# A change to a kernel

A Trainium2 kernel in raw Bass. Each change is traced through the code before it is run; then its result is given, and at the end why.

## The inputs

From the reference program:

~~~python
kernel_name = 'mk_vit_tower_cls_d1_tok_img768_r4_b27b77'
~~~

The reference program's inputs, by name, type and shape:

~~~text
x: float32 [64, 3, 224, 224]
cls_tok: float32 [1, 1, 192]
L0_tok_W_proj: float32 [192, 768]
L0_tok_b_proj: float32 [192]
L0_attn_wq: float32 [4, 192, 192]
L0_attn_wk: float32 [4, 192, 192]
L0_attn_wv: float32 [4, 192, 192]
L0_attn_wo: float32 [4, 192, 192]
L0_attn_w_gate: float32 [192, 768]
L0_attn_w_up: float32 [192, 768]
L0_ffn_gate_w: float32 [192, 4]
L0_ffn_gate_b: float32 [4]
L0_ffn_gate_center: float32 [4]
L0_ffn_w1: float32 [4, 192, 768]
L0_ffn_b1: float32 [4, 768]
L0_ffn_w2: float32 [4, 768, 192]
L0_ffn_b2: float32 [4, 192]
~~~

## The kernel

This version passes the check below. Parts that the changes do not touch are left out, as marked.

~~~python
from contextlib import ExitStack
import concourse.bass as bass
from concourse import mybir
F32 = mybir.dt.float32
F16 = mybir.dt.float16
ALU = mybir.AluOpType
ACT = mybir.ActivationFunctionType
AX_X = mybir.AxisListType.X
IMGS = 64
PAIR = 2
STEPS = IMGS // PAIR
TOK = 197
TP = PAIR * TOK
D = 192
KB = 96
DB = D // KB
PATCH = 768
PKT = PATCH // 128
E = 4
HD = 16
G = E * D // KB
HG = KB // HD
HU = HG // 2
VW = 2 * HD + 1
WIN = 64
HID = 768
HM = HID // 128
ROWS = (128, TOK - 128)
QW = (0, 128)
KW0 = (0, TOK - 2 * 69)
KWN = (128, 138)
UNITS = G * 8
WSCALE = 256.0
INV = 1.0 / WSCALE
DVE_SHIFTS = (3,)
MASKED = 61440.0
MASK_ID = 16384.0
LN_EPS = 1e-5
def tile_of(tt):
    half, img = tt // 2, tt % 2
    return half, img, TOK * img + 128 * half, ROWS[half]
def unit_of(u):
    return u // 8, u // 4 % 2, u // 2 % 2, u % 2
def vit_layer(nc, x_t, wp, tok_bias, wqkv, wo, wgu, gate_w, gate_bc, w1, b1, w2, b2, ident, mask_id,
              masks, head_mask, out):
    with ExitStack() as ctx:
        def sb(name, shape, dt=F32):
            return ctx.enter_context(nc.sbuf_tensor(name, shape, dt))
        def sem(name):
            return ctx.enter_context(nc.semaphore(name))
        wp_s = sb("wp_s", [128, 2, PKT, D], F16)
        wqkv_s = sb("wqkv_s", [128, 2, 3, 2, E * D], F16)
        wgu_s = sb("wgu_s", [128, 2, 2 * E, 2 * D], F16)
        w1_s = sb("w1_s", [128, 2, 2, E, HID], F16)
        w2_s = sb("w2_s", [128, 2, E, HM, D], F16)
        gate_s = sb("gate_s", [128, 2, 2, E], F16)
        b2_s = sb("b2_s", [E, 2, D], F16)
        b1_s = sb("b1_s", [128, E, HM])
        tok_bias_s = sb("tok_bias_s", [128, 2, D])
        gate_bc_s = sb("gate_bc_s", [128, 2, E])
        rank_s = sb("rank_s", [128, E])
        ident_s = sb("ident_s", [128, 128])
        mask_id_s = sb("mask_id_s", [128, 128], F16)
        masks_s = sb("masks_s", [128, HU * sum(KWN)], F16)
        head_mask_s = sb("head_mask_s", [KB, HG], F16)
        x_s = sb("x_s", [128, 2, PKT, TP], F16)
        h_next = sb("h_next", [128, 4, D])
        h = sb("h", [128, 4, D])
        z = sb("z", [128, 4, 256])
        zt1 = sb("zt1", [128, 3, TP], F16)
        zt2 = sb("zt2", [128, 3, TP], F16)
        stats = sb("stats", [128, 4, 6])
        mv = sb("mv", [128, 4, 2])
        veps = sb("veps", [128, 4])
        rstd = sb("rstd", [128, 4])
        power = sb("power", [128, 4])
        qt_f, kt_f = sb("qt_f", [128, 2 * G * TP], F16), sb("kt_f", [128, 2 * G * TP], F16)
        kmask_f = sb("kmask_f", [128, 4 * HG * TP], F16)
        v_f = sb("v_f", [128, PAIR * 3 * E * 12 * VW], F16)
        qt = qt_f[0:KB].rearrange("p (g s t) -> p g s t", s=2, g=G)
        kt = kt_f[0:KB].rearrange("p (g s t) -> p g s t", s=2, g=G)
        ot = qt_f[:].rearrange("p (e c t) -> p e c t", e=E, c=4)
        kmask = kmask_f[:].rearrange("p (b s h t) -> p b s h t", b=2, s=2, h=HG)
        v = v_f[:].rearrange("p (i n h c) -> p i n h c", i=PAIR, n=3, h=E * 12)
        XR, PR = 4, 3
        p_s = sb("p_s", [128, XR * HU * KWN[1]])
        sig = p_s[:, 0:4 * D].rearrange("p (t d) -> p t d", t=4)
        gated = p_s[:, 4 * D:8 * D].rearrange("p (t d) -> p t d", t=4)
        smin = sb("smin", [128, XR, HU])
        pt = sb("pt", [128, PR, 2, HU * KWN[1]], F16)
        o_raw = sb("o_raw", [128, 2, PAIR, HG, VW])
        o_rcp = sb("o_rcp", [128, 2, PAIR, HG, 1])
        o_e = sb("o_e", [128, 2, 4, 256])
        lg = sb("lg", [128, 4, E])
# ... lines 95 to 98 left out
        GR = 3
# ... lines 100 to 104 left out
        bank = [ctx.enter_context(nc.psum_tensor(f"bank{n}", [128, 512], F32)) for n in range(8)]
        const_in = sem("const_in")
        stage_in = sem("stage_in")
        x_in = sem("x_in")
        y_out = sem("y_out")
        split_hi = sem("split_hi")
        split_lo = sem("split_lo")
        merge_mm = sem("merge_mm")
        names = """patch_mm z1_ready z2_ready z1t_mm z1t_hi z1t_lo z2t_mm z2t_hi z2t_lo var_ready rstd_ready
            proj_mm proj_hi proj_lo v_dup k_masked scores_mm min_ready shifted p_ready pt_mm pt_hi pt_lo pv_mm
            o_copied o_summed o_rcp_ready o_twice o_ready ot_mm ot_hi ot_lo gu_mm sig_ready dve_own h_moved
            lg_mm onehot_ready oht_mm oht_ready b2_mm acc_ready hid_mm gel_ready ht_hi ht_lo ffn_mm
            x_hi x_lo""".split()
        S = {n: sem(n) for n in names}
        nums = sorted(s.num for s in S.values())
        assert nums == list(range(nums[0], nums[0] + len(nums)))
        per_turn = range(nums[0], nums[-1] + 1)
        stage_a = v_f[:].bitcast(F32)
        stage_b = kmask_f[:].bitcast(F32)
        merge_a = qt_f[0:KB].bitcast(F32)
        merge_b = kt_f[0:KB].bitcast(F32)
        wo_raw = merge_a[:, 0:DB * E * 256].rearrange("p (k e i) -> p k e i", k=DB, e=E)
        wgu_raw = merge_b[:, 0:G * 2 * D].rearrange("p (g n) -> p g n", g=G)
        def flat(t, part, rows):
            a = t[0:rows, part]
            n = len(a.shape)
            return a if n == 2 else a.rearrange({3: "p a b -> p (a b)", 4: "p a b c -> p (a b c)"}[n])
        half1 = E * HID
        n_qkv, n_w2, n_wp, n_gate = 3 * 2 * E * D, E * HM * D, PKT * D, 2 * E
        splits = [
            (stage_a, 0, n_qkv, 128, wqkv, lambda s: flat(wqkv_s, s, 128), WSCALE, 0),
            (stage_b, 0, half1, 128, w1[:, 0:half1], lambda s: flat(w1_s, s, 128)[:, 0:half1], WSCALE, 0),
            (stage_b, half1, n_wp, 128, wp, lambda s: flat(wp_s, s, 128), WSCALE, 0),
# ... lines 138 to 143 left out
        D_PASSES = ((0, 0, 0), (0, 0, 1), (1, 0, 0), (0, 1, 2), (1, 1, 2))
        def product(psum, passes):
            for n, (stat, mov) in enumerate(passes):
                mm = nc.tensor.matmul(psum, stat, mov, start=(n == 0), stop=(n == len(passes) - 1))
            return mm
        def patch_tile(tt):
            _, _, c0, rows = tile_of(tt)
            product(bank[tt][0:rows, 0:D], [(x_s[:, s, k, c0:c0 + rows], wp_s[:, m, k, :])
                                            for k in range(PKT) for s, m in ((0, 0), (0, 1), (1, 0))]
                    ).then_inc(S["patch_mm"], 1)
        def turn(pe, z, ready, b0, done):
            for tt in range(4):
                _, _, c0, rows = tile_of(tt)
                if ready:
                    pe.wait_ge(S[ready], tt + 1)
                for blk in range(2):
                    mm = nc.tensor.transpose(bank[b0 + blk][:, c0:c0 + rows],
                                             z[0:rows, tt, 128 * blk:128 * blk + 128], ident_s[0:rows, 0:rows])
            mm.then_inc(S[done], 1)
        def high_of(act, b0, target, done, his):
            act.wait_ge(S[done], 1)
            for blk in range(2):
                nc.scalar.copy(target[:, 2 * blk, :], bank[b0 + blk][:, 0:TP]).then_inc(S[his], 1)
        def low_of(dve, b0, target, his, los):
            dve.wait_ge(S[his], 1)
            nc.vector.tensor_tensor(target[:, 1, :], bank[b0][:, 0:TP], target[:, 0, :],
                                    ALU.subtract).then_inc(S[los], 1)
            dve.wait_ge(S[his], 2)
            nc.vector.tensor_tensor(target[64:128, 2, :], bank[b0 + 1][64:128, 0:TP], target[64:128, 2, :],
                                    ALU.subtract).then_inc(S[los], 1)
        class Chain:
            def __init__(self, dve):
                self.dve, self.n = dve, 0
            def __call__(self, ins):
                self.n += 1
                ins.then_inc(S["dve_own"], 1)
                self.dve.wait_ge(S["dve_own"], self.n)
        def moments(chain, src, tt):
            half, img, _, rows = tile_of(tt)
            chain(nc.vector.bn_stats(stats[0:rows, tt, :], src[0:rows, tt, :]))
            chain(nc.vector.bn_aggr(mv[0:rows, tt, :], stats[0:rows, tt, :]))
            if img == 1:
                nc.vector.tensor_scalar(veps[0:rows, 2 * half:2 * half + 2], mv[0:rows, tt - 1:tt + 1, 1],
                                        LN_EPS, None, ALU.add).then_inc(S["var_ready"], 1)
        def inverse_std(pool, times):
            for half in range(2):
                t0, rows = 2 * half, ROWS[half]
                pool.wait_ge(S["var_ready"], 2 * times + half + 1)
                nc.gpsimd.tensor_tensor(rstd[0:rows, t0:t0 + 2], veps[0:rows, t0:t0 + 2],
                                        power[0:rows, t0:t0 + 2], ALU.pow).then_inc(S["rstd_ready"], 1)
        def normalise(dve, times, src, z, ready, tt):
            half, _, _, rows = tile_of(tt)
            dve.wait_ge(S["rstd_ready"], 2 * times + half + 1)
            for z0, z_n, s0 in ((0, D, 0), (D, 64, 128)):
                ins = nc.vector.tensor_scalar(z[0:rows, tt, z0:z0 + z_n], src[0:rows, tt, s0:s0 + z_n],
                                              mv[0:rows, tt, 0:1], rstd[0:rows, tt:tt + 1], ALU.subtract,
                                              ALU.mult)
            ins.then_inc(S[ready], 1)
        def embed(dve, chain):
            for tt in range(4):
                half, _, _, rows = tile_of(tt)
                dve.wait_ge(S["patch_mm"], tt + 1)
                chain(nc.vector.scalar_tensor_tensor(out=h_next[0:rows, tt, :], in0=bank[tt][0:rows, 0:D],
                                                     scalar=INV, in1=tok_bias_s[0:rows, half, :],
                                                     op0=ALU.mult, op1=ALU.add))
                moments(chain, h_next, tt)
            for tt in range(4):
                normalise(dve, 0, h_next, z, "z1_ready", tt)
        def logits():
            for tt in range(4):
                _, _, c0, rows = tile_of(tt)
                mm = product(bank[6][0:rows, E * tt:E * tt + E],
                             [(zt2[:, zi, c0:c0 + rows], gate_s[:, s, blk, :]) for s, blk, zi in D_PASSES])
            mm.then_inc(S["lg_mm"], 1)
        def choose(dve, chain):
            dve.wait_ge(S["lg_mm"], 1)
            for half in range(2):
# ... lines 221 to 235 left out
                nc.vector.tensor_scalar(onehot_inv[0:rows, t0:t0 + 2, :], oh, INV, None,
                                        ALU.mult).then_inc(S["onehot_ready"], 1)
        def turn_onehot(pe):
            pe.wait_ge(S["onehot_ready"], 2)
            for tt in range(4):
                _, _, c0, rows = tile_of(tt)
                mm = nc.tensor.transpose(bank[7][0:E, c0:c0 + rows], onehot[0:rows, tt, :],
                                         ident_s[0:rows, 0:rows])
            mm.then_inc(S["oht_mm"], 1)
        def copy_onehot(dve):
            dve.wait_ge(S["oht_mm"], 1)
            nc.vector.tensor_copy(oht[:], bank[7][0:E, 0:TP]).then_inc(S["oht_ready"], 1)
        def bias2(pe):
            pe.wait_ge(S["oht_ready"], 1)
            for tt in range(4):
                half, img, c0, rows = tile_of(tt)
                mm = product(bank[6 + half][0:rows, D * img:D * img + D],
                             [(oht[:, c0:c0 + rows], b2_s[:, s, :]) for s in range(2)])
                if img == 1:
                    mm.then_inc(S["b2_mm"], 1)
        def add_bias2(dve):
            for half in range(2):
                rows, t0 = ROWS[half], 2 * half
                dve.wait_ge(S["b2_mm"], half + 1)
                nc.vector.tensor_tensor(acc[0:rows, t0:t0 + 2, :], acc[0:rows, t0:t0 + 2, :],
                                        bank[6 + half][0:rows, 0:2 * D].rearrange("p (t d) -> p t d", t=2),
                                        ALU.add).then_inc(S["acc_ready"], 1)
        def hidden_mm(pe, e):
            for m in range(HM):
                a = HM * e + m
                if a >= 2:
                    pe.wait_ge(S["gel_ready"], a - 1)
                product(bank[5 + a % 2][:, 0:TP], [(w1_s[:, s, blk, e, 128 * m:128 * m + 128], zt2[:, zi, :])
                                                   for s, blk, zi in D_PASSES]).then_inc(S["hid_mm"], 1)
        def hidden_act(act, e):
            for m in range(HM):
                a = HM * e + m
                act.wait_ge(S["hid_mm"], a + 1)
                if a >= GR:
                    act.wait_ge(S["ht_lo"], a - GR + 1)
                nc.scalar.activation(gel[:, a % GR, :], bank[5 + a % 2][:, 0:TP], ACT.Gelu,
                                     bias=b1_s[:, e, m:m + 1], scale=INV).then_inc(S["gel_ready"], 1)
        def hidden_split(dve, e, in_loop):
            for m in range(HM):
                a = HM * e + m
                dve.wait_ge(S["gel_ready"], a + 1)
                if m == 0 and e == 0 and in_loop:
                    dve.wait_ge(S["x_lo"], 1)
                if m == 0 and e >= 1:
                    dve.wait_ge(S["ffn_mm"], 4 * e)
                nc.vector.tensor_copy(ht[:, 0, m, :], gel[:, a % GR, :]).then_inc(S["ht_hi"], 1)
                dve.wait_ge(S["ht_hi"], a + 1)
                nc.vector.tensor_tensor(ht[:, 1, m, :], gel[:, a % GR, :], ht[:, 0, m, :],
                                        ALU.subtract).then_inc(S["ht_lo"], 1)
        def expert_mm(pe, b):
            e, tt = b // 4, b % 4
            _, _, c0, rows = tile_of(tt)
            pe.wait_ge(S["ht_lo"], HM * (e + 1))
            pe.wait_ge(S["acc_ready"], 2 + b)
            product(bank[7][0:rows, 0:D], [(ht[:, s, m, c0:c0 + rows], w2_s[:, w, e, m, :])
                                           for m in range(HM) for s, w in ((0, 0), (0, 1), (1, 0))]
                    ).then_inc(S["ffn_mm"], 1)
        def add_expert(dve, b):
            e, tt = b // 4, b % 4
            rows = tile_of(tt)[3]
            dve.wait_ge(S["ffn_mm"], b + 1)
            dve.wait_ge(S["acc_ready"], 2 + b)
            nc.vector.scalar_tensor_tensor(out=acc[0:rows, tt, :], in0=bank[7][0:rows, 0:D],
                                           scalar=onehot_inv[0:rows, tt, e:e + 1], in1=acc[0:rows, tt, :],
                                           op0=ALU.mult, op1=ALU.add).then_inc(S["acc_ready"], 1)
        def store(sp, pair):
            for tt in range(4):
                half, img, _, rows = tile_of(tt)
                sp.wait_ge(S["acc_ready"], 2 + 4 * (E - 1) + tt + 1)
                sp.dma_start(out[pair, img, 128 * half:128 * half + rows, :],
                             acc[0:rows, tt, :]).then_inc(y_out, 16)
        with nc.Block() as block:
            @block.sync
            def _(sp):
                sp.dma_start(x_raw, x_t[0]).then_inc(x_in, 16)
                consts = [(ident_s, ident), (mask_id_s, mask_id), (masks_s, masks), (head_mask_s, head_mask),
                          (tok_bias_s, tok_bias), (b1_s, b1)]
                sp.dma_start(gate_bc_s[:], gate_bc).then_inc(y_out, 16)
                sp.dma_start(wo_raw, wo).then_inc(const_in, 16)
                sp.dma_start(wgu_raw, wgu).then_inc(const_in, 16)
                for n, (stage, c0, cols, rows, src, _, _, free) in enumerate(splits):
                    if free:
                        sp.wait_ge(split_lo, free)
                    sp.dma_start(stage[0:rows, c0:c0 + cols], src).then_inc(stage_in, 16)
                    sp.wait_ge(stage_in, 16 * (n + 1))
                for dst, src in consts:
                    sp.dma_start(dst[:], src).then_inc(const_in, 16)
                sp.wait_ge(const_in, 16 * (2 + len(consts)))
            @block.scalar
            def _(act):
                for n, (stage, c0, cols, rows, _, target, scale, _) in enumerate(splits):
                    act.wait_ge(stage_in, 16 * (n + 1))
                    nc.scalar.activation(target(0), stage[0:rows, c0:c0 + cols], ACT.Copy,
                                         scale=scale).then_inc(split_hi, 1)
                for g in range(2 * E):
                    act.wait_ge(merge_mm, g + 1)
                    nc.scalar.activation(wgu_s[:, 0, g, :], bank[g][:, 0:2 * D], ACT.Copy,
                                         scale=WSCALE).then_inc(split_hi, 1)
                act.wait_ge(x_in, 16)
                nc.scalar.copy(x_s[:, 0], x_raw).then_inc(split_hi, 1)
            @block.vector
            def _(dve):
                for n, (stage, c0, cols, rows, _, target, scale, _) in enumerate(splits):
                    dve.wait_ge(split_hi, n + 1)
                    nc.vector.scalar_tensor_tensor(out=target(1), in0=stage[0:rows, c0:c0 + cols],
                                                   scalar=scale, in1=target(0), op0=ALU.mult,
                                                   op1=ALU.subtract).then_inc(split_lo, 1)
                for g in range(2 * E):
                    dve.wait_ge(split_hi, len(splits) + g + 1)
                    nc.vector.scalar_tensor_tensor(out=wgu_s[:, 1, g, :], in0=bank[g][:, 0:2 * D],
                                                   scalar=WSCALE, in1=wgu_s[:, 0, g, :], op0=ALU.mult,
                                                   op1=ALU.subtract).then_inc(split_lo, 1)
                dve.wait_ge(split_hi, len(splits) + 2 * E + 1)
                nc.vector.tensor_tensor(x_s[:, 1], x_raw, x_s[:, 0], ALU.subtract).then_inc(split_lo, 1)
                dve.wait_ge(split_lo, 4)
                nc.vector.memset(v[:, :, :, :, 2 * HD:VW], 1.0)
                nc.vector.memset(power[:], -0.5)
                for e in range(E):
                    nc.vector.memset(rank_s[:, e:e + 1], float(E - e))
            @block.tensor
            def _(pe):
                pe.wait_ge(const_in, 16 * 2)
                for g in range(2 * E):
                    e, i0 = g // 2, g % 2 * 128
                    for k in range(DB):
                        mm = nc.tensor.matmul(bank[g][:, 0:2 * D], wo_raw[:, k, e, i0:i0 + 128],
                                              wgu_raw[:, e * DB + k, :], start=(k == 0), stop=(k == DB - 1))
                    mm.then_inc(merge_mm, 1)
        with nc.Block() as block:
            @block.sync
            def _(sp):
                sp.dma_start(x_raw, x_t[1]).then_inc(x_in, 16)
            @block.tensor
            def _(pe):
                for tt in range(4):
                    patch_tile(tt)
                turn(pe, z, "z1_ready", 4, "z1t_mm")
            @block.scalar
            def _(act):
                high_of(act, 4, zt1, "z1t_mm", "z1t_hi")
            @block.gpsimd
            def _(pool):
                inverse_std(pool, 0)
            @block.vector
            def _(dve):
                embed(dve, Chain(dve))
                low_of(dve, 4, zt1, "z1t_hi", "z1t_lo")
                dve.wait_ge(S["z1t_mm"], 1)
                nc.vector.memset(z[:], 0.0)
                nc.vector.memset(acc[:], 0.0)
        nc.all_engine_barrier(sems_to_clear=per_turn)
        proj = [("k", 0), ("q", 0)] + [("v", n) for n in range(8)]
        for g in range(1, G):
            proj += [("k", g), ("q", g)]
        v_first, PB = 2, 6
        AT_LOGITS, AT_CHOOSE, AT_ONEHOT, AT_BIAS2, AT_ADD2 = 4, 6, 12, 16, 19
        def proj_psum(n):
            kind, j = proj[n]
            if kind == "v":
                return bank[n % PB][0:ROWS[j // 4], 0:2 * D]
            return bank[n % PB][0:KB, 0:TP]
        def proj_target(n, part):
            kind, j = proj[n]
            if kind == "v":
                half, img, _, rows = tile_of(j // 2)
                return v[0:rows, img, 2 * half, 24 * (j % 2):24 * (j % 2) + 24, part * HD:part * HD + HD]
            return (kt if kind == "k" else qt)[:, j, part, :]
        def proj_src(n):
            p = proj_psum(n)
            return p.rearrange("p (h d) -> p h d", d=HD) if proj[n][0] == "v" else p
        def proj_scale(n):
            return -INV * HD ** -0.5 if proj[n][0] == "q" else INV
        def o_bank(rows):
            return bank[4][0:rows, 0:PAIR * HG * VW].rearrange("p (i h c) -> p i h c", i=PAIR, h=HG)
        def p_slot(u):
            c0 = u % XR * HU * KWN[1]
            return p_s[0:ROWS[unit_of(u)[1]], c0:c0 + HU * KWN[unit_of(u)[1]]]
        def split_heads(ap):
            return ap.rearrange("p (h k) -> p h k", h=HU)
        def shift_on_dve(u):
            return u % 4 in DVE_SHIFTS
        LAG_T, LAG_PV = 2, 3
        LAG_OC, LAG_OR = 4, 5
        OT_STEP = 28
        HID_STEP = 1
        OUT_STEPS = (4, 7, 10, 13)
        PIPE = 16 * (E - 1) + OT_STEP + 1
        def window_at(s, lag):
            u = s - lag
            return u // 4 if 0 <= u < UNITS and u % 4 == 3 else None
        def hidden_at(s):
            return s // 16 if s < UNITS and s % 16 == HID_STEP else None
        def output_at(s):
            return 4 * (s // 16) + OUT_STEPS.index(s % 16) if 0 <= s < UNITS and s % 16 in OUT_STEPS else None
        def turned_at(s):
            return (s - OT_STEP) // 16 if s >= OT_STEP and (s - OT_STEP) % 16 == 0 else None
        with nc.Fori(0, STEPS) as i:
            with nc.Block(no_gpsimd_drain=True) as block:
                @block.sync
                def _(sp):
                    for img in range(PAIR):
                        sp.wait_ge(S["proj_lo"], v_first + 2 * img + 2)
                        sp.dma_start(v[0:69, img, 1], v[KW0[1]:128, img, 0]).then_inc(S["v_dup"], 16)
                    sp.wait_ge(S["ffn_mm"], 4 * E)
                    sp.dma_start(x_raw, x_t[(i + 2) % STEPS]).then_inc(x_in, 16)
                    store(sp, (i + (STEPS - 1)) % STEPS)
                @block.tensor
                def _(pe):
                    turn(pe, z, None, 6, "z2t_mm")
                    for n, (kind, j) in enumerate(proj):
                        if n == AT_LOGITS:
                            pe.wait_ge(S["z2t_lo"], 2)
                            logits()
# ... lines 454 to 457 left out
                        if n >= PB:
                            pe.wait_ge(S["proj_lo"], n - PB + 1)
                        if kind == "v":
                            _, _, c0, rows = tile_of(j // 2)
                            w0 = 2 * D * (j % 2)
                            passes = [(zt1[:, zi, c0:c0 + rows], wqkv_s[:, s, 2, blk, w0:w0 + 2 * D])
                                      for s, blk, zi in D_PASSES]
                        else:
                            m = 0 if kind == "q" else 1
                            passes = [(wqkv_s[:, s, m, blk, KB * j:KB * j + KB], zt1[:, zi, :])
                                      for s, blk, zi in D_PASSES]
                        product(proj_psum(n), passes).then_inc(S["proj_mm"], 1)
                    def scores(u):
                        g, half, hh, img = unit_of(u)
                        q0, rows = TOK * img + QW[half], ROWS[half]
                        k0, kn = TOK * img + KW0[half], KWN[half]
                        if u % 8 == 0:
                            pe.wait_ge(S["k_masked"], 2 * (g + 1))
                        if u >= 2:
                            pe.wait_ge(S["p_ready"], u - 1)
                        ps = bank[u % 2][0:rows, 0:HU * kn]
                        m0 = half * HU * KWN[0]
                        product(ps, [(qt[:, g, s, q0:q0 + rows],
                                      kmask[0:KB, g % 2, m, HU * hh:HU * hh + HU, k0:k0 + kn])
                                     for s, m in ((0, 0), (0, 1), (1, 0))]
                                + [(mask_id_s[0:rows, 0:rows], masks_s[0:rows, m0:m0 + HU * kn])]
                                ).then_inc(S["scores_mm"], 1)
                    def turn_p(u):
                        _, half, _, _ = unit_of(u)
                        rows, kn, nk = ROWS[half], KWN[half], (128, 69)[half]
                        pe.wait_ge(S["p_ready"], u + 1)
                        if u >= 2:
                            pe.wait_ge(S["pt_lo"], u - 1)
                        for b in range(HU * kn // nk):
                            mm = nc.tensor.transpose(bank[2 + u % 2][0:nk, b * nk:b * nk + rows],
                                                     p_slot(u)[:, b * nk:b * nk + nk],
                                                     ident_s[0:rows, 0:rows])
                        mm.then_inc(S["pt_mm"], 1)
                    def times_v(u):
                        g, half, hh, img = unit_of(u)
                        w = u // 4
                        rows, nk = ROWS[half], (128, 69)[half]
                        pe.wait_ge(S["pt_lo"], u + 1)
                        if u == 4:
                            pe.wait_ge(S["v_dup"], 32)
                        if u % 4 == 0 and w >= 1:
                            pe.wait_ge(S["o_copied"], w)
                        for j in range(HU):
# ... lines 506 to 511 left out
                            mm = product(o_bank(rows)[:, img, HU * hh + j, :], passes)
                        mm.then_inc(S["pv_mm"], 1)
                    def turn_o(e):
                        pe.wait_ge(S["o_ready"], 4 * e + 4)
                        for blk in range(2):
                            for tt in range(4):
                                _, _, c0, rows = tile_of(tt)
                                mm = nc.tensor.transpose(bank[5 + blk][:, c0:c0 + rows],
                                                         o_e[0:rows, e % 2, tt, 128 * blk:128 * blk + 128],
                                                         ident_s[0:rows, 0:rows])
                            mm.then_inc(S["ot_mm"], 1)
                    pe.wait_ge(S["proj_lo"], len(proj))
                    pe.wait_ge(S["acc_ready"], 2)
                    for s in range(PIPE):
# ... lines 526 to 540 left out
                        if e is not None:
# ... lines 542 to 544 left out
                            turn_o(e)
                    pe.wait_ge(S["pt_lo"], UNITS)
                    for tt in range(4):
                        patch_tile(tt)
# ... lines 549 to 558 left out
                def _(act):
                    nc.scalar.copy(h[:, 0:2], h_next[:, 0:2])
                    nc.scalar.copy(h[0:ROWS[1], 2:4], h_next[0:ROWS[1], 2:4]).then_inc(S["h_moved"], 1)
                    high_of(act, 6, zt2, "z2t_mm", "z2t_hi")
                    for n in range(len(proj)):
                        act.wait_ge(S["proj_mm"], n + 1)
                        nc.scalar.activation(proj_target(n, 0), proj_src(n), ACT.Copy,
                                             scale=proj_scale(n)).then_inc(S["proj_hi"], 1)
                        if n == PB:
                            act.wait_ge(x_in, 16 * i + 32)
                            nc.scalar.copy(x_s[:, 0], x_raw).then_inc(S["x_hi"], 1)
                    for s in range(PIPE):
                        w = window_at(s, LAG_OC)
                        if w is not None:
                            rows = ROWS[w % 2]
                            act.wait_ge(S["pv_mm"], 4 * w + 4)
                            if w >= 2:
                                act.wait_ge(S["o_ready"], w - 1)
                            nc.scalar.copy(o_raw[0:rows, w % 2], o_bank(rows)).then_inc(S["o_copied"], 1)
                        u = s - LAG_T
                        if 0 <= u < UNITS:
                            half = unit_of(u)[1]
                            nk, n = (128, 69)[half], HU * KWN[half]
                            act.wait_ge(S["pt_mm"], u + 1)
                            if u >= PR:
                                act.wait_ge(S["pv_mm"], u - PR + 1)
                            nc.scalar.copy(pt[0:nk, u % PR, 0, 0:n], bank[2 + u % 2][0:nk, 0:n]
                                           ).then_inc(S["pt_hi"], 1)
                        if s < UNITS:
                            half = unit_of(s)[1]
                            rows, kn = ROWS[half], KWN[half]
                            if shift_on_dve(s):
                                act.wait_ge(S["shifted"], 1 + sum(shift_on_dve(j) for j in range(s)))
                                ins = nc.scalar.activation(p_slot(s), p_slot(s), ACT.Exp, scale=-1.0)
                            else:
                                act.wait_ge(S["min_ready"], s + 1)
                                if s >= XR:
                                    act.wait_ge(S["pt_mm"], s - XR + 1)
                                for j in range(HU):
                                    ins = nc.scalar.activation(
                                        p_slot(s)[:, j * kn:j * kn + kn], bank[s % 2][0:rows, j * kn:j * kn + kn],
                                        ACT.Exp, scale=-1.0, bias=smin[0:rows, s % XR, j:j + 1])
                            ins.then_inc(S["p_ready"], 1)
                        e = hidden_at(s)
                        if e is not None:
                            hidden_act(act, e)
                        e = turned_at(s)
                        if e is not None:
                            for blk in range(2):
                                act.wait_ge(S["ot_mm"], 2 * e + blk + 1)
                                nc.scalar.copy(ot[:, e, 2 * blk, :], bank[5 + blk][:, 0:TP]
                                               ).then_inc(S["ot_hi"], 1)
                    for tt in range(4):
                        rows = tile_of(tt)[3]
                        act.wait_ge(S["gu_mm"], tt + 1)
                        nc.scalar.activation(sig[0:rows, tt, :], bank[4 + tt][0:rows, 0:D], ACT.Exp,
                                             scale=-INV).then_inc(S["sig_ready"], 1)
                        if tt == 2:
                            high_of(act, 0, zt1, "z1t_mm", "z1t_hi")
                @block.gpsimd
                def _(pool):
                    def mask_keys(g):
                        for s in range(2):
                            if s == 0 and g >= 2:
                                pool.wait_ge(S["scores_mm"], 8 * (g - 1))
                            nc.gpsimd.tensor_tensor(
                                kmask[0:KB, g % 2, s], kt[:, g, s, :].unsqueeze(1).broadcast_to([KB, HG, TP]),
                                head_mask_s[:].unsqueeze(2).broadcast_to([KB, HG, TP]),
                                ALU.mult).then_inc(S["k_masked"], 1)
                    def divide(w):
                        half, g = w % 2, w // 2
                        e, gp, rows = g // 2, g % 2, ROWS[half]
                        o = o_e[0:rows, e % 2, 2 * half:2 * half + 2]
                        mine = o[:, :, KB * gp:KB * gp + KB].rearrange("p t (h d) -> p t h d", d=HD)
                        pool.wait_ge(S["o_copied"], w + 1)
                        if e >= 2 and gp == 0:
                            pool.wait_ge(S["ot_mm"], 2 * (e - 1))
                        nc.gpsimd.tensor_tensor(mine, o_raw[0:rows, w % 2, :, :, 0:HD],
                                                o_raw[0:rows, w % 2, :, :, HD:2 * HD],
                                                ALU.add).then_inc(S["o_summed"], 1)
                        pool.wait_ge(S["o_summed"], w + 1)
                        pool.wait_ge(S["o_rcp_ready"], w + 1)
                        rcp = o_rcp[0:rows, w % 2]
                        if gp == 1:
                            twice = o[:, :, D:256].rearrange("p t (h d) -> p t h d", d=HD)
                            nc.gpsimd.tensor_tensor(twice, mine[:, :, 2:HG], rcp[:, :, 2:HG].broadcast_to(
                                [rows, PAIR, HG - 2, HD]), ALU.mult).then_inc(S["o_twice"], 1)
                            pool.wait_ge(S["o_twice"], 2 * e + half + 1)
                        nc.gpsimd.tensor_tensor(mine, mine, rcp.broadcast_to([rows, PAIR, HG, HD]),
                                                ALU.mult).then_inc(S["o_ready"], 1)
                    pool.wait_ge(S["proj_lo"], 1)
                    mask_keys(0)
                    pool.wait_ge(S["x_hi"], 1)
                    nc.gpsimd.tensor_tensor(x_s[:, 1], x_raw, x_s[:, 0], ALU.subtract).then_inc(S["x_lo"], 1)
                    pool.wait_ge(S["proj_lo"], len(proj))
                    for g in range(G):
                        if g + 1 < G:
                            mask_keys(g + 1)
                        if g >= 1:
                            divide(2 * g - 1)
                        divide(2 * g)
                    divide(2 * G - 1)
                    inverse_std(pool, 0)
                    inverse_std(pool, 1)
                @block.vector
                def _(dve):
                    chain = Chain(dve)
                    low_of(dve, 6, zt2, "z2t_hi", "z2t_lo")
                    for n in range(len(proj)):
                        dve.wait_ge(S["proj_hi"], n + 1)
                        nc.vector.scalar_tensor_tensor(out=proj_target(n, 1), in0=proj_src(n),
                                                       scalar=proj_scale(n), in1=proj_target(n, 0),
                                                       op0=ALU.mult, op1=ALU.subtract).then_inc(S["proj_lo"], 1)
                        if n == AT_CHOOSE:
                            choose(dve, chain)
# ... lines 674 to 678 left out
                    for s in range(PIPE):
                        if s < UNITS:
# ... lines 681 to 683 left out
                            least = smin[0:rows, s % XR, :]
                            dve.wait_ge(S["scores_mm"], s + 1)
                            nc.vector.tensor_reduce(least, ps, AX_X, ALU.min).then_inc(S["min_ready"], 1)
                            if shift_on_dve(s):
                                dve.wait_ge(S["min_ready"], s + 1)
                                if s >= XR:
                                    dve.wait_ge(S["pt_mm"], s - XR + 1)
                                nc.vector.tensor_tensor(split_heads(p_slot(s)), ps,
                                                        least.unsqueeze(2).broadcast_to([rows, HU, kn]),
                                                        ALU.subtract).then_inc(S["shifted"], 1)
                        u = s - LAG_T
                        if 0 <= u < UNITS:
                            half = unit_of(u)[1]
                            nk, n = (128, 69)[half], HU * KWN[half]
                            dve.wait_ge(S["pt_hi"], u + 1)
                            nc.vector.tensor_tensor(pt[0:nk, u % PR, 1, 0:n], bank[2 + u % 2][0:nk, 0:n],
                                                    pt[0:nk, u % PR, 0, 0:n], ALU.subtract
                                                    ).then_inc(S["pt_lo"], 1)
                        w = window_at(s, LAG_OR)
                        if w is not None:
# ... lines 704 to 744 left out
        with nc.Block() as block:
            @block.sync
            def _(sp):
                store(sp, STEPS - 1)
                sp.wait_ge(y_out, 64 * STEPS + 80)
            @block.tensor
            def _(pe):
                turn(pe, z, None, 6, "z2t_mm")
                pe.wait_ge(S["z2t_lo"], 2)
                logits()
                turn_onehot(pe)
                bias2(pe)
                for e in range(E):
                    if e == 0:
                        pe.wait_ge(S["acc_ready"], 2)
                    hidden_mm(pe, e)
                    for tt in range(4):
                        expert_mm(pe, 4 * e + tt)
            @block.scalar
            def _(act):
                high_of(act, 6, zt2, "z2t_mm", "z2t_hi")
                for e in range(E):
                    hidden_act(act, e)
            @block.vector
            def _(dve):
                low_of(dve, 6, zt2, "z2t_hi", "z2t_lo")
                choose(dve, Chain(dve))
                copy_onehot(dve)
                add_bias2(dve)
                for e in range(E):
                    hidden_split(dve, e, False)
                    for tt in range(4):
                        add_expert(dve, 4 * e + tt)
def layouts(x, cls_tok, L0_tok_W_proj, L0_tok_b_proj, L0_attn_wq, L0_attn_wk, L0_attn_wv, L0_attn_wo,
# ... lines 779 to 782 left out
    def rows(a, kb):
        return a.reshape(-1, kb, *a.shape[1:]).swapaxes(0, 1)
    def packed(a):
        return np.stack([a[0:128], np.concatenate([a[128:D], a[128:D]])], 1)
    p = x.reshape(IMGS, 3, 14, 16, 14, 16).transpose(1, 3, 5, 0, 2, 4).reshape(PATCH, STEPS, PAIR, TOK - 1)
    x_t = np.zeros((STEPS, 128, PKT, PAIR, TOK), f)
    x_t[..., 1:] = p.reshape(PKT, 128, STEPS, PAIR, TOK - 1).transpose(2, 1, 0, 3, 4)
    tok_bias = np.empty((128, 2, D), f)
    tok_bias[:] = L0_tok_b_proj
    tok_bias[0, 0] = cls_tok[0, 0]
    gate_bc = np.empty((128, 2, E), f)
    gate_bc[:, 0] = L0_ffn_gate_b
    gate_bc[:, 1] = L0_ffn_gate_center
    wqkv = np.stack([packed(w.transpose(2, 0, 1).reshape(D, E * D))
                     for w in (L0_attn_wq, L0_attn_wk, L0_attn_wv)], 1)
    wgu = np.concatenate([L0_attn_w_gate.T, L0_attn_w_up.T], 1)
    masks = []
    for half in range(2):
        q = QW[half] + np.arange(128)[:, None]
        k = KW0[half] + np.arange(KWN[half])[None, :]
        m = np.where((q - k >= 0) & (q - k < WIN), 0.0, MASKED)
        masks.append(np.tile(m, (1, HU)))
    c = np.ascontiguousarray
    return dict(
        x_t=x_t.reshape(STEPS, 128, PKT, TP),
        wp=c(rows(L0_tok_W_proj.T, 128).reshape(128, -1)),
        tok_bias=tok_bias,
        wqkv=c(wqkv.reshape(128, -1)),
        wo=c(rows(packed(L0_attn_wo.transpose(2, 1, 0)).transpose(2, 3, 1, 0).reshape(D, E, 256), KB)),
        wgu=c(rows(wgu, KB)),
        gate_w=c(packed(L0_ffn_gate_w).reshape(128, -1)),
        gate_bc=gate_bc,
        w1=c(packed(L0_ffn_w1.transpose(1, 0, 2)).reshape(128, -1)),
        b1=c(L0_ffn_b1.reshape(E, HM, 128).transpose(2, 0, 1)),
        w2=c(L0_ffn_w2.reshape(E, HM, 128, D).transpose(2, 0, 1, 3).reshape(128, -1)),
        b2=c(L0_ffn_b2),
        ident=np.eye(128, dtype=f),
        mask_id=(MASK_ID * np.eye(128)).astype(np.float16),
        masks=np.concatenate(masks, 1).astype(np.float16),
        head_mask=np.kron(np.eye(HG), np.ones((HD, 1))).astype(np.float16),
    )
def kernel(**inputs):
    import numpy as np
    from concourse import bacc
    from concourse.bass_utils import run_bass_kernel_spmd
    arrays = layouts(**{k: np.asarray(a) for k, a in inputs.items()})
    nc = bacc.Bacc("TRN2", target_bir_lowering=False, num_devices=1)
    args = {n: nc.dram_tensor(f"{n}_dram", a.shape, mybir.dt.from_np(a.dtype), kind="ExternalInput").ap()
            for n, a in arrays.items()}
    out = nc.dram_tensor("out_dram", (STEPS, PAIR, TOK, D), F32, kind="ExternalOutput").ap()
    vit_layer(nc, **args, out=out)
    r = run_bass_kernel_spmd(nc, [{f"{n}_dram": a for n, a in arrays.items()}], core_ids=[0])
    return r.results[0]["out_dram"].reshape(IMGS, TOK, D)
~~~

## The check

Each version is built for the chip and then run in the instruction-level simulator with its race detector on. The run must end, and the outputs must be finite and agree with the reference within bounds. A version can fail by a data race, a semaphore race, a deadlock, NaN or inf, wrong values, a read of memory that it has not written, or a refusal by the build. The simulator fills memory that was never written with NaN and refuses most reads of bytes that still belong to an earlier tile.

## Change 1, to the kernel above

~~~diff
--- before.py
+++ after.py
@@ -21,6 +21,8 @@
 G = E * D // KB
 HG = KB // HD
 HU = HG // 2
+HP = HG // 2
+KS, QS = 3, 2
 VW = 2 * HD + 1
 WIN = 64
 HID = 768
@@ -42,7 +44,7 @@
 def unit_of(u):
     return u // 8, u // 4 % 2, u // 2 % 2, u % 2
 def vit_layer(nc, x_t, wp, tok_bias, wqkv, wo, wgu, gate_w, gate_bc, w1, b1, w2, b2, ident, mask_id,
-              masks, head_mask, out):
+              masks, out):
     with ExitStack() as ctx:
         def sb(name, shape, dt=F32):
             return ctx.enter_context(nc.sbuf_tensor(name, shape, dt))
@@ -62,7 +64,6 @@
         ident_s = sb("ident_s", [128, 128])
         mask_id_s = sb("mask_id_s", [128, 128], F16)
         masks_s = sb("masks_s", [128, HU * sum(KWN)], F16)
-        head_mask_s = sb("head_mask_s", [KB, HG], F16)
         x_s = sb("x_s", [128, 2, PKT, TP], F16)
         h_next = sb("h_next", [128, 4, D])
         h = sb("h", [128, 4, D])
@@ -75,12 +76,13 @@
         rstd = sb("rstd", [128, 4])
         power = sb("power", [128, 4])
         qt_f, kt_f = sb("qt_f", [128, 2 * G * TP], F16), sb("kt_f", [128, 2 * G * TP], F16)
-        kmask_f = sb("kmask_f", [128, 4 * HG * TP], F16)
+        stacks_f = sb("stacks_f", [128, (KS * HG + QS * HP) * TP], F16)
         v_f = sb("v_f", [128, PAIR * 3 * E * 12 * VW], F16)
         qt = qt_f[0:KB].rearrange("p (g s t) -> p g s t", s=2, g=G)
         kt = kt_f[0:KB].rearrange("p (g s t) -> p g s t", s=2, g=G)
         ot = qt_f[:].rearrange("p (e c t) -> p e c t", e=E, c=4)
-        kmask = kmask_f[:].rearrange("p (b s h t) -> p b s h t", b=2, s=2, h=HG)
+        kst = stacks_f[0:KB, 0:KS * HG * TP].rearrange("p (b h t) -> p b h t", b=KS, h=HG)
+        qst = stacks_f[0:KB, KS * HG * TP:].rearrange("p (b h t) -> p b h t", b=QS, h=HP)
         v = v_f[:].rearrange("p (i n h c) -> p i n h c", i=PAIR, n=3, h=E * 12)
         XR, PR = 4, 3
         p_s = sb("p_s", [128, XR * HU * KWN[1]])
@@ -111,7 +113,7 @@
         split_lo = sem("split_lo")
         merge_mm = sem("merge_mm")
         names = """patch_mm z1_ready z2_ready z1t_mm z1t_hi z1t_lo z2t_mm z2t_hi z2t_lo var_ready rstd_ready
-            proj_mm proj_hi proj_lo v_dup k_masked scores_mm min_ready shifted p_ready pt_mm pt_hi pt_lo pv_mm
+            proj_mm proj_hi proj_lo v_dup stacked0 stacked1 stacked2 scores_mm min_ready shifted p_ready pt_mm pt_hi pt_lo pv_mm
             o_copied o_summed o_rcp_ready o_twice o_ready ot_mm ot_hi ot_lo gu_mm sig_ready dve_own h_moved
             lg_mm onehot_ready oht_mm oht_ready b2_mm acc_ready hid_mm gel_ready ht_hi ht_lo ffn_mm
             x_hi x_lo""".split()
@@ -120,7 +122,7 @@
         assert nums == list(range(nums[0], nums[0] + len(nums)))
         per_turn = range(nums[0], nums[-1] + 1)
         stage_a = v_f[:].bitcast(F32)
-        stage_b = kmask_f[:].bitcast(F32)
+        stage_b = stacks_f[:].bitcast(F32)
         merge_a = qt_f[0:KB].bitcast(F32)
         merge_b = kt_f[0:KB].bitcast(F32)
         wo_raw = merge_a[:, 0:DB * E * 256].rearrange("p (k e i) -> p k e i", k=DB, e=E)
@@ -313,7 +315,7 @@
             @block.sync
             def _(sp):
                 sp.dma_start(x_raw, x_t[0]).then_inc(x_in, 16)
-                consts = [(ident_s, ident), (mask_id_s, mask_id), (masks_s, masks), (head_mask_s, head_mask),
+                consts = [(ident_s, ident), (mask_id_s, mask_id), (masks_s, masks),
                           (tok_bias_s, tok_bias), (b1_s, b1)]
                 sp.dma_start(gate_bc_s[:], gate_bc).then_inc(y_out, 16)
                 sp.dma_start(wo_raw, wo).then_inc(const_in, 16)
@@ -383,6 +385,7 @@
                 inverse_std(pool, 0)
             @block.vector
             def _(dve):
+                nc.vector.memset(kst, 0.0)
                 embed(dve, Chain(dve))
                 low_of(dve, 4, zt1, "z1t_hi", "z1t_lo")
                 dve.wait_ge(S["z1t_mm"], 1)
@@ -410,6 +413,8 @@
             return p.rearrange("p (h d) -> p h d", d=HD) if proj[n][0] == "v" else p
         def proj_scale(n):
             return -INV * HD ** -0.5 if proj[n][0] == "q" else INV
+        def twos(t, g, part, r0, rows):
+            return t[:, g, part, :].rearrange("(h r) t -> r h t", r=2 * HD)[r0:r0 + rows]
         def o_bank(rows):
             return bank[4][0:rows, 0:PAIR * HG * VW].rearrange("p (i h c) -> p i h c", i=PAIR, h=HG)
         def p_slot(u):
@@ -438,9 +443,24 @@
             with nc.Block(no_gpsimd_drain=True) as block:
                 @block.sync
                 def _(sp):
+                    def stack(g):
+                        sp.wait_ge(S["proj_lo"], 2 if g == 0 else 2 * g + 10)
+                        if g >= QS:
+                            sp.wait_ge(S["scores_mm"], 8 * (g - QS + 1))
+                        for b in range(3):
+                            sp.dma_start(qst[32 * b:32 * b + 32, g % QS],
+                                         twos(qt, g, (0, 0, 1)[b], 0, 32)).then_inc(S[f"stacked{g % 3}"], 16)
+                            for j in range(2):
+                                r0 = 32 * b + HD * j
+                                sp.dma_start(kst[r0:r0 + HD, g % KS, j:HG:2],
+                                             twos(kt, g, (0, 1, 0)[b], HD * j, HD)
+                                             ).then_inc(S[f"stacked{g % 3}"], 16)
+                    stack(0)
                     for img in range(PAIR):
                         sp.wait_ge(S["proj_lo"], v_first + 2 * img + 2)
                         sp.dma_start(v[0:69, img, 1], v[KW0[1]:128, img, 0]).then_inc(S["v_dup"], 16)
+                    for g in range(1, G):
+                        stack(g)
                     sp.wait_ge(S["ffn_mm"], 4 * E)
                     sp.dma_start(x_raw, x_t[(i + 2) % STEPS]).then_inc(x_in, 16)
                     store(sp, (i + (STEPS - 1)) % STEPS)
@@ -472,16 +492,19 @@
                         q0, rows = TOK * img + QW[half], ROWS[half]
                         k0, kn = TOK * img + KW0[half], KWN[half]
                         if u % 8 == 0:
-                            pe.wait_ge(S["k_masked"], 2 * (g + 1))
+                            pe.wait_ge(S[f"stacked{g % 3}"], 16 * 9 * (g // 3 + 1))
                         if u >= 2:
                             pe.wait_ge(S["p_ready"], u - 1)
                         ps = bank[u % 2][0:rows, 0:HU * kn]
                         m0 = half * HU * KWN[0]
-                        product(ps, [(qt[:, g, s, q0:q0 + rows],
-                                      kmask[0:KB, g % 2, m, HU * hh:HU * hh + HU, k0:k0 + kn])
-                                     for s, m in ((0, 0), (0, 1), (1, 0))]
-                                + [(mask_id_s[0:rows, 0:rows], masks_s[0:rows, m0:m0 + HU * kn])]
-                                ).then_inc(S["scores_mm"], 1)
+                        nc.tensor.matmul(ps, mask_id_s[0:rows, 0:rows], masks_s[0:rows, m0:m0 + HU * kn],
+                                         start=True, stop=False)
+                        for two, j0, j1 in ((0, 0, 2), (1, 2, 3)) if hh == 0 else ((1, 0, 1), (2, 1, 3)):
+                            h0 = HU * hh
+                            mm = nc.tensor.matmul(ps[:, j0 * kn:j1 * kn], qst[:, g % QS, two, q0:q0 + rows],
+                                                  kst[:, g % KS, h0 + j0:h0 + j1, k0:k0 + kn],
+                                                  start=False, stop=True)
+                        mm.then_inc(S["scores_mm"], 1)
                     def turn_p(u):
                         _, half, _, _ = unit_of(u)
                         rows, kn, nk = ROWS[half], KWN[half], (128, 69)[half]
@@ -617,14 +640,6 @@
                             high_of(act, 0, zt1, "z1t_mm", "z1t_hi")
                 @block.gpsimd
                 def _(pool):
-                    def mask_keys(g):
-                        for s in range(2):
-                            if s == 0 and g >= 2:
-                                pool.wait_ge(S["scores_mm"], 8 * (g - 1))
-                            nc.gpsimd.tensor_tensor(
-                                kmask[0:KB, g % 2, s], kt[:, g, s, :].unsqueeze(1).broadcast_to([KB, HG, TP]),
-                                head_mask_s[:].unsqueeze(2).broadcast_to([KB, HG, TP]),
-                                ALU.mult).then_inc(S["k_masked"], 1)
                     def divide(w):
                         half, g = w % 2, w // 2
                         e, gp, rows = g // 2, g % 2, ROWS[half]
@@ -646,14 +661,9 @@
                             pool.wait_ge(S["o_twice"], 2 * e + half + 1)
                         nc.gpsimd.tensor_tensor(mine, mine, rcp.broadcast_to([rows, PAIR, HG, HD]),
                                                 ALU.mult).then_inc(S["o_ready"], 1)
-                    pool.wait_ge(S["proj_lo"], 1)
-                    mask_keys(0)
                     pool.wait_ge(S["x_hi"], 1)
                     nc.gpsimd.tensor_tensor(x_s[:, 1], x_raw, x_s[:, 0], ALU.subtract).then_inc(S["x_lo"], 1)
-                    pool.wait_ge(S["proj_lo"], len(proj))
                     for g in range(G):
-                        if g + 1 < G:
-                            mask_keys(g + 1)
                         if g >= 1:
                             divide(2 * g - 1)
                         divide(2 * g)
@@ -819,7 +829,6 @@
         ident=np.eye(128, dtype=f),
         mask_id=(MASK_ID * np.eye(128)).astype(np.float16),
         masks=np.concatenate(masks, 1).astype(np.float16),
-        head_mask=np.kron(np.eye(HG), np.ones((HD, 1))).astype(np.float16),
     )
 def kernel(**inputs):
     import numpy as np
~~~

### Trace

1. The diff, hunk by hunk.
 - Constants: `HP = 3`, `KS, QS = 3, 2`.
 - `head_mask` leaves the signature, SBUF, the constant loads and `layouts`.
 - `kmask_f` becomes `stacks_f`, viewed as `kst` [96, 3, 6, 394] and `qst` [96, 2, 3, 394]. `stage_b` now views `stacks_f`.
 - Semaphore `k_masked` becomes `stacked0..2`.
 - VectorE gains `memset(kst, 0.0)` in the second block.
 - `twos` views a slice of `qt` or `kt` as [row, head pair, token].
 - The sync queue gains `stack(g)`: nine DMAs per group.
 - `scores` issues the mask matmul first, then two matmuls on column parts of `ps`.
 - GpSimd loses `mask_keys` and two `proj_lo` waits.

2. Space and names. The old buffer held 4\*6\*394 = 9456 fp16 elements per partition; the new one holds (18 + 6)\*394 = 9456. `stage_b` therefore keeps its size. The constant list has five entries, and its wait uses `len(consts)`. The semaphore count rises by two, and the contiguity assertion covers whatever is in `names`. The sum closes.

3. Is every byte of the stacks written before PE reads it? For `b` = 0, 1, 2, `qst[32*b:32*b+32, g % QS]` fills all 96 partitions and three pairs. `kst[r0:r0+HD, g % KS, j:HG:2]`, with `r0 = 32*b + 16*j`, fills rows 0..15 of each block for heads 0, 2, 4 and rows 16..31 for heads 1, 3, 5. The other half of each block is zero from the memset, and every visit to a slot writes the same places, so the zeros persist. The memset stands in the block after the one whose ACT and DVE read `stage_b`, and `all_engine_barrier` stands between it and the loop. Partitions 96..127 are not read. No unwritten read follows.

4. Is the product the old one? The query parts are `(0, 0, 1)` and the key parts `(0, 1, 0)`: hi\*hi, hi\*lo, lo\*hi, the same three terms as before. For `hh = 0`, head columns 0..1 use pair 0 and column 2 uses pair 1 (head 2). For `hh = 1`, `h0 = 3`: column 0 is head 3 with pair 1, and columns 1..2 are heads 4 and 5 with pair 2. In each case the zero half of `kst` removes the other head of the pair. The contraction is 96 rows, and widths are at most 414 columns, inside one bank. Operands are fp16 in SBUF with fp32 PSUM output.

5. Does the new accumulation order lose the mask? The mask matmul with `start=True` writes all `HU*kn` columns of `rows` partitions. The following matmuls have `start=False` on disjoint column parts, 0..2 and 2..3 or 0..1 and 1..3. The Trainium skill's PSUM page says that a matmul without the first flag adds where the bit is set, and that the stop flag has no effect. Both parts add to the mask exactly once. The increment is on the last matmul, and matmuls complete in program order, so `scores_mm` still means the whole unit.

6. Does the SP wait cover the projections? `k` of group g ≥ 1 is entry 2g + 8 and `q` is 2g + 9, so `2 * g + 10` completions are needed: g = 1 gives 12, g = 7 gives 24 = `len(proj)`. Group 0 needs 2. DVE increments `proj_lo` in order, each after its ACT high part. These waits cover both parts.

7. Are slots reused too soon? `stack(2)` waits for `scores_mm` 8, so group 0 has finished with `qst` slot 0. `stack(3)` waits for 16, which frees `qst` slot 1 (group 1) and `kst` slot 0 (group 0). `stack(7)` waits for 48: groups 0..5 are finished, freeing `qst` slot 1 (group 5) and `kst` slot 1 (group 4). In the next turn groups 0 and 1 have no scores wait, but the previous turn ends its Block first.

8. Can a DMA count be met by the wrong increments? Each group posts 9\*16 = 144. PE waits 144 for groups 0..2, 288 for 3..5 and 432 for 6 and 7. `stack(g + 3)` waits for `8*(g + 2)` scores, and the scores of group g began only after PE's full wait on that group. One semaphore never has two groups in flight. Group 7 is waited on before its scores, so no DMA of the stacks is open when the turn's semaphores are cleared. These waits suffice.

9. Is `qt` overwritten under a DMA read? `ot[:, e]` covers the bytes of `qt` groups 2e and 2e + 1. ACT writes it after `ot_mm`, after `turn_o`, which waits for `o_ready` 4e + 4. That chain includes the scores of group 2e + 1, hence its complete `stacked` count. The DMA reads have ended. Lines 704 to 744 are left out; no printed line there reuses `kt`.

10. Does SP deadlock? Units 4 onward need `v_dup`; SP issues both copies after `stack(0)` and before `stack(1)`. Their `proj_lo` waits, up to 6, are met by projections that do not depend on scores. `stack(g)` waits only for groups up to g - 2, whose stacks were issued earlier. The `x_raw` reload and `store` come later, and the current turn's `x_in` count came from the previous prefetch. The order is acyclic.

11. Do the removed GpSimd waits guard something else? `divide(w)` waits for `o_copied`, `o_rcp_ready` and, for reuse of `o_e`, `ot_mm`. The `x_s[:, 1]` subtraction waits for `x_hi`. Neither reads a projection directly, so the removed `proj_lo` waits served only `mask_keys`.

12. Is the source view of the DMA legal? `rearrange("(h r) t -> r h t", r=2 * HD)` on `qt` makes [32, 3, 394], where the middle dimension steps 32 partitions. The Trainium skill's DMA page warns about this form: it builds and runs, but on the chip the DGE takes partitions from dimension 0 only and applies later steps inside that row. One row of `qt_f` is 6304 elements, so on the chip the second pair would be fetched 32\*6304\*2 = 403456 bytes along the partition, not from partition 32. That is a silicon hazard for heads 2..5. The check, however, runs in the simulator. The page reports a chip measurement and a successful build, and the Trainium skill does not say that the simulator reproduces the addressing. If it resolves the pattern as flat partition-and-element indexing, the bytes are those step 4 needs. If it follows the chip, the scores are wrong or the access is out of bounds. This step stays open.

13. Weighing. Counts, slots, aliases, accumulation and waits all close. The only fault found is the partition step in the middle dimension of `twos`, a defect on the chip whose effect in the check depends on how the simulator indexes the pattern. The riskiest ordering, reuse of `qst` and `kst`, is closed by `sp.wait_ge(S["scores_mm"], 8 * (g - QS + 1))`. The forecast is a narrow pass in the simulator, with wrong values as the main alternative.

Verdict before the run: it passes the check (chance of passing: 57 in 100).

### Result

The version was refused by the build.

~~~text
AssertionError: Cannot rearrange SBTensorHandle or PSumTensorHandle across different partitions
  line 444, in vit_layer: @block.sync
  line 458, in _: stack(0)
  line 452, in stack: twos(qt, g, (0, 0, 1)[b], 0, 32)).then_inc(S[f"stacked{g % 3}"], 16)
  line 417, in twos: return t[:, g, part, :].rearrange("(h r) t -> r h t", r=2 * HD)[r0:r0 + rows]
~~~

## Trying a fix

Step 12 found this view and treated it only as a chip hazard. The assertion refuses `rearrange("(h r) t -> r h t", r=2 * HD)` in `twos` at line 417, reached from the first query copy of `stack(0)`, because it splits partitions. Each 32-partition pair needs its own DMA.

~~~diff
--- before.py
+++ after.py
@@ -414,6 +414,7 @@
         def proj_scale(n):
             return -INV * HD ** -0.5 if proj[n][0] == "q" else INV
-        def twos(t, g, part, r0, rows):
-            return t[:, g, part, :].rearrange("(h r) t -> r h t", r=2 * HD)[r0:r0 + rows]
+        def one_pair(t, g, part, h, r0, rows):
+            p0 = 2 * HD * h + r0
+            return t[p0:p0 + rows, g, part, :]
         def o_bank(rows):
             return bank[4][0:rows, 0:PAIR * HG * VW].rearrange("p (i h c) -> p i h c", i=PAIR, h=HG)
@@ -449,11 +450,13 @@
                             sp.wait_ge(S["scores_mm"], 8 * (g - QS + 1))
                         for b in range(3):
-                            sp.dma_start(qst[32 * b:32 * b + 32, g % QS],
-                                         twos(qt, g, (0, 0, 1)[b], 0, 32)).then_inc(S[f"stacked{g % 3}"], 16)
-                            for j in range(2):
-                                r0 = 32 * b + HD * j
-                                sp.dma_start(kst[r0:r0 + HD, g % KS, j:HG:2],
-                                             twos(kt, g, (0, 1, 0)[b], HD * j, HD)
+                            for h in range(HP):
+                                sp.dma_start(qst[32 * b:32 * b + 32, g % QS, h],
+                                             one_pair(qt, g, (0, 0, 1)[b], h, 0, 32)
                                              ).then_inc(S[f"stacked{g % 3}"], 16)
+                                for j in range(2):
+                                    r0 = 32 * b + HD * j
+                                    sp.dma_start(kst[r0:r0 + HD, g % KS, 2 * h + j],
+                                                 one_pair(kt, g, (0, 1, 0)[b], h, HD * j, HD)
+                                                 ).then_inc(S[f"stacked{g % 3}"], 16)
                     stack(0)
                     for img in range(PAIR):
@@ -493,5 +496,5 @@
                         k0, kn = TOK * img + KW0[half], KWN[half]
                         if u % 8 == 0:
-                            pe.wait_ge(S[f"stacked{g % 3}"], 16 * 9 * (g // 3 + 1))
+                            pe.wait_ge(S[f"stacked{g % 3}"], 16 * 9 * HP * (g // 3 + 1))
                         if u >= 2:
                             pe.wait_ge(S["p_ready"], u - 1)
~~~

Every source and destination is now a plain range of partitions, so the refused view is gone. Each group has 3 * 3 * 3 = 27 DMAs and posts 432; the PE wait becomes 432, 864 or 1296, matching the groups on each semaphore. Slots and bytes are unchanged. The remaining risks are the split accumulation over the mask, left-out lines, and a race that the refused build hid; a pass is likely. Chance of passing: 80 in 100.

The patched version stopped with an error in the simulator.

~~~text
RuntimeError: I-850: start=False matmul into bank0 outside an open accumulation group in that PSUM bank (none started, already stopped, or the data belongs to another group): missing start=True?
~~~

### A second try, on top of the first

The first fault is gone: the build finished, and a second fault that it hid now shows in `scores`. The message names bank0, the bank of even units. There the mask matmul opens one group over all `HU * kn` columns with `start=True, stop=False`. The loop then issues two matmuls with `start=False, stop=True`. The first one closes the group, so the second meets `already stopped`. The change's loop line with a constant `stop=True` set this off; step 5 judged only the written-bits. One repair is to put each `start=False` matmul inside an open group. Moving the stop to the last matmul would likely do, but closes a whole-width group with a partial write. One `product` group per column part, mask included, closes exactly its own columns, as the consecutive groups of `logits` do.

~~~diff
--- before.py
+++ after.py
@@ -501,11 +501,11 @@
                         ps = bank[u % 2][0:rows, 0:HU * kn]
                         m0 = half * HU * KWN[0]
-                        nc.tensor.matmul(ps, mask_id_s[0:rows, 0:rows], masks_s[0:rows, m0:m0 + HU * kn],
-                                         start=True, stop=False)
                         for two, j0, j1 in ((0, 0, 2), (1, 2, 3)) if hh == 0 else ((1, 0, 1), (2, 1, 3)):
                             h0 = HU * hh
-                            mm = nc.tensor.matmul(ps[:, j0 * kn:j1 * kn], qst[:, g % QS, two, q0:q0 + rows],
-                                                  kst[:, g % KS, h0 + j0:h0 + j1, k0:k0 + kn],
-                                                  start=False, stop=True)
+                            mm = product(ps[:, j0 * kn:j1 * kn],
+                                         [(qst[:, g % QS, two, q0:q0 + rows],
+                                           kst[:, g % KS, h0 + j0:h0 + j1, k0:k0 + kn]),
+                                          (mask_id_s[0:rows, 0:rows],
+                                           masks_s[0:rows, m0 + j0 * kn:m0 + j1 * kn])])
                         mm.then_inc(S["scores_mm"], 1)
                     def turn_p(u):
~~~

Each part now runs start, then stop, before the next opens. The second start clears only written-bits; the first part's finished sums stay, and nothing adds to them later. The mask repeats per head, so slices from `j0 * kn` to `j1 * kn` match, and together they cover all three heads once. `scores_mm` still follows the last matmul. The price is a fourth matmul per unit; a race in the stacks or left-out lines remains the main risk. Chance of passing: 86 in 100.

The patched version passed the check.

The run confirms that both faults are gone in the check, which covers no chip. Single-block DMAs cure the partition step. The second edit keeps every `start=False` matmul inside its own group and adds no wait. Given up are nine DMAs per group, now 27, and the one full-width mask matmul, now two part-width ones.

## Why change 1 failed

The rule that decides the first refusal comes from the message: a `rearrange` of a raw Bass SBUF or PSUM tensor (an `SBTensorHandle` or `PSumTensorHandle`) may not move or split the partitions. The Trainium skill's SBUF page gives the related rule that an operand's partitions come from dimension 0 alone. Its DMA page, on `(k p) f -> p k f`, says that such a view builds and runs; this builder stops earlier. Before the change `kt[:, g, s, :]` kept all its partitions in place.

The second fault has a rule of its own, read from its message and from the order of the matmuls in `scores`: in the simulator a `start=False` matmul issued as here, with only `start` and `stop` given, needs an accumulation group that is still open in its bank, and such a matmul's stop ends the group even for columns that the stopping matmul did not write. The old `product` call in `scores` obeyed it, with one start, one stop and the full width throughout. The Trainium skill's PSUM page says that the stop flag has no observable effect on hardware, so the page's rules give step 5's sums; the simulator's group rule is stricter.

On a chip. The build refuses this version, so no program exists and nothing reaches a chip.

The trace in hindsight. Step 12 found the right expression and noted that "the middle dimension steps 32 partitions", but then asked only how the simulator would index it, relying on "a successful build". The printed rearranges in the old kernel whose source is an SBUF or PSUM tensor keep `p` alone and first. That contrast should have put a build refusal among the outcomes; step 13 left it out.

Step 5 judged the accumulation by the written-bits and took a stop flag without effect on hardware as harmless in the check. It did not ask what `stop=True` on the first of two parts does to a group that the simulator tracks. Step 13 then counted accumulation among the closed points. The first try's forecast did name the split accumulation as a risk, and the run bore it out.

The counts in steps 6 to 8 hold on recount for nine DMAs per group, as does the 403456 bytes in step 12. In the patched version the count per group is three times as large, and PE's wait carries the same factor `HP`.

To carry over. When a change adds a `rearrange` to a raw Bass SBUF tensor (an `SBTensorHandle`), check that the partition dimension is neither split nor moved into a later dimension; this builder refuses that while the view is made. Reach several partition blocks by separate slices, or lay the data out so that one block serves. When one accumulation is split into column parts, check also that no part stops the group while another still has to add to it.
